# A change to a kernel

A Trainium2 kernel in Tile for eight cores. Each change is traced through the code before it is run; then its result is given, and at the end why.

## The inputs

From the reference program:

~~~python
kernel_name = 'mk_prb_d1_jaxref_r8_3ebd5c'
~~~

The reference program's inputs, by name, type and shape, before any split over the cores:

~~~text
L0_attn_hidden_states: bfloat16 [16, 512, 128]
L0_attn_Wq: bfloat16 [128, 128]
L0_attn_bq: bfloat16 [128]
L0_attn_Wk: bfloat16 [128, 128]
L0_attn_bk: bfloat16 [128]
L0_attn_Wv: bfloat16 [128, 128]
L0_attn_bv: bfloat16 [128]
L0_attn_Wo: bfloat16 [128, 128]
L0_attn_bo: bfloat16 [128]
L0_attn_rel_k: bfloat16 [41, 8]
L0_attn_rel_v: bfloat16 [41, 8]
L0_ffn_g1: bfloat16 [128]
L0_ffn_g2: bfloat16 [128]
L0_ffn_Wq: bfloat16 [128, 128]
L0_ffn_Wkc: bfloat16 [32, 128]
L0_ffn_Wvc: bfloat16 [32, 128]
L0_ffn_Wo: bfloat16 [128, 128]
L0_ffn_Wr: bfloat16 [8, 128]
L0_ffn_expert_bias: bfloat16 [8]
L0_ffn_sW1: bfloat16 [128, 128]
L0_ffn_sW2: bfloat16 [128, 128]
L0_ffn_sW3: bfloat16 [128, 128]
L0_ffn_eW1: bfloat16 [8, 128, 128]
L0_ffn_eW2: bfloat16 [8, 128, 128]
L0_ffn_eW3: bfloat16 [8, 128, 128]
~~~

## The kernel

This version passes the check below. Parts that the changes do not touch are left out, as marked.

~~~python
import numpy as np
import ml_dtypes
import concourse.tile as tile
import concourse.bass as bass
from concourse import mybir
F32 = mybir.dt.float32
F32R = mybir.dt.float32r
BF = mybir.dt.bfloat16
AF = mybir.ActivationFunctionType
OP = mybir.AluOpType
AX = mybir.AxisListType
BIG = 1e30
def input_shard_spec():
    return {"L0_attn_hidden_states": (("core_a", "core_b", "hbm"), None, None)}
def _consts():
# ... lines 16 to 43 left out
    mbd = np.zeros((4, 4, 8, 32)); seli = np.zeros((4, 4, 8, 4, 32))
    for j in range(4):
        mbd[:, j, :, 3 - j::4] = 1
    for i in range(4):
        for d in range(8):
            seli[i, :, d, i, d] = 1
    c["mbd"] = mbd.reshape(128, 32); c["seli"] = seli.reshape(128, 128)
    return c
def kernel(tc, ins, outs):
    nc = tc.nc
    V, A, G, T = nc.vector, nc.scalar, nc.gpsimd, nc.tensor
    def full(t):
        return t[tuple(slice(None) for _ in t.shape)]
# ... lines 57 to 60 left out
    names = ["ident", "sel", "mr0", "ind", "ohk", "ohv", "mbd", "seli"]
# ... lines 62 to 66 left out
    from contextlib import ExitStack
    RT32 = float(np.sqrt(32.0))
    with ExitStack() as es:
        P1 = es.enter_context(tc.sbuf_pool(name="p1", bufs=1))
        PA = es.enter_context(tc.sbuf_pool(name="pa", bufs=2))
        DP = es.enter_context(tc.tile_pool(name="dp", bufs=1, space=bass.MemoryType.DRAM))
        cur = {}
        def ring(shape, dt=F32, name="S"):
            return cur["ps"].tile(shape, dt, name=name, tag="S", bufs=cur["nS"])
        def misc(shape, dt=F32, name="M"):
            return cur["ps"].tile(shape, dt, name=name, tag="M", bufs=cur["nM"])
        def avb(shape, name):
            return cur["ps"].tile(shape, F32, name=name, tag="AV", bufs=1)
        def mm(out, lhsT, rhs, start, stop=True, **k):
            T.matmul(out, lhsT=lhsT, rhs=rhs, start=start, stop=stop, skip_group_check=True, **k)
# ... lines 82 to 88 stand in the diff
        ID, IDF, MQ = C["ident"], CF[:, 0:128], CF[:, 128:640]
        def load(ap, shape, name, eng=nc.sync):
            t = P1.tile(shape, BF, name=name)
            eng.dma_start(out=t[:], in_=ap)
            return t
        nc.scalar.dma_start(out=CF[:], in_=cf_d[:, :])
        nc.scalar.dma_start(out=CB[:], in_=cb_d[:, :])
        fWq = load(F_("Wq"), [128, 128], "fWq")
        fWkc = load(F_("Wkc"), [32, 128], "fWkc")
        g12 = P1.tile([128, 2], BF, name="g12")
        nc.sync.dma_start(out=g12[:, 0:1], in_=F_("g1").unsqueeze(1))
        fWvc = load(F_("Wvc"), [32, 128], "fWvc")
        fWo = load(F_("Wo"), [128, 128], "fWo")
        aWq = load(A_("Wq"), [128, 128], "aWq")
        aWk = load(A_("Wk"), [128, 128], "aWk")
# ... lines 104 to 109 left out
        nc.sync.dma_start(out=cols[:, 0:1], in_=A_("bq").unsqueeze(1))
        nc.sync.dma_start(out=cols[:, 1:2], in_=A_("bk").unsqueeze(1))
        rk41 = load(rk, [41, 8], "rk41")
        rv41 = load(rv, [41, 8], "rv41")
        bvb = P1.tile([128, 128], BF, name="bvb")
        nc.sync.dma_start(out=bvb[:], in_=A_("bv").partition_broadcast(128))
        rvb = P1.tile([128, 2, 8], BF, name="rvb")
        nc.sync.dma_start(out=rvb[:], in_=bass.AP(rvt, 0, [[0, 128], [320, 2], [1, 8]]))
        aWo = load(A_("Wo"), [128, 128], "aWo")
        bob = P1.tile([128, 128], BF, name="bob")
        nc.sync.dma_start(out=bob[:], in_=A_("bo").partition_broadcast(128))
        nc.sync.dma_start(out=g12[:, 1:2], in_=F_("g2").unsqueeze(1))
        fWr = load(F_("Wr"), [8, 128], "fWr")
        ebb = P1.tile([128, 8], BF, name="ebb")
        nc.sync.dma_start(out=ebb[:], in_=F_("expert_bias").partition_broadcast(128))
        Wn = {}
        for n in ("1", "3", "2"):
            t = P1.tile([128, 9, 128], BF, name="Wn" + n)
# ... lines 128 to 134 stand in the diff
        A.activation(out=wup[:], in_=neg[:, 0:1], func=AF.Exp)
# ... lines 136 to 143 stand in the diff
            V.tensor_copy(out=VF[:, 1, :, 32 * s:32 * s + 32],
# ... lines 145 to 153 stand in the diff
        nmr = P1.tile([128, 8], F32, name="nmr")
        xnb = P1.tile([128, 8, 128], BF, name="xnb", tag="xnb")
        nx = P1.tile([128, 8, 128], F32, name="nx")
        g12f = P1.tile([128, 2], F32, name="g12f")
        V.tensor_copy(out=g12f[:, 0:1], in_=g12[:, 0:1])
        nh = P1.tile([128, 1024], BF, name="nh")
        nl = P1.tile([128, 1024], BF, name="nl")
        xnT = P1.tile([128, 1024], BF, name="xnT")
        for b in range(2):
            sl, cl = slice(4 * b, 4 * b + 4), slice(512 * b, 512 * b + 512)
            for t in range(4 * b, 4 * b + 4):
                V.bn_stats(out=st[:, t, :], in_=X[:, t, :])
            for t in range(4 * b, 4 * b + 4):
                V.bn_aggr(out=mv[:, t, :], in_=st[:, t, :])
            V.tensor_scalar(out=vv[:, b, 0, :], in0=mv[:, sl, 1], scalar1=1e-5, scalar2=None, op0=OP.add)
            V.tensor_scalar(out=vv[:, b, 1, :], in0=mv[:, sl, 1], scalar1=1.0 + 1e-6, scalar2=1e-11, op0=OP.mult, op1=OP.add)
            vf = vv[:, b].rearrange("p a b -> p (a b)")
            pw0 = G.tensor_tensor(out=vf, in0=vf, in1=neg[:, 0:8], op=OP.pow)
            V.scalar_tensor_tensor(out=nmr[:, sl], in0=mv[:, sl, 0], scalar=-1.0, in1=vv[:, b, 0, :], op0=OP.mult, op1=OP.mult)
            ptr = misc([128, 4, 128])
            for t in range(4):
                V.tensor_scalar(out=nx[:, 4 * b + t, :], in0=X[:, 4 * b + t, :], scalar1=mv[:, 4 * b + t, 0:1],
                                scalar2=vv[:, b, 1, t:t + 1], op0=OP.subtract, op1=OP.mult)
                T.transpose(ptr[:, t, :], nx[:, 4 * b + t, :], IDF)
            A.activation(out=nh[:, cl], in_=ptr[:].rearrange("p a b -> p (a b)"), func=AF.Identity, scale=g12f[:, 0:1])
            V.scalar_tensor_tensor(out=nl[:, cl], in0=ptr[:].rearrange("p a b -> p (a b)"), scalar=g12f[:, 0:1], in1=nh[:, cl],
                                   op0=OP.mult, op1=OP.subtract)
        ptw = misc([128, 8, 128], BF)
# ... lines 182 to 207 stand in the diff
        WvT = P1.tile([128, 128], BF, name="WvT")
        WoT = P1.tile([128, 128], BF, name="WoT")
        SELQ = P1.tile([128, 512], BF, name="SELQ")
        D = P1.tile([128, 1], F32, name="D")
        bqk = P1.tile([128, 8], F32, name="bqk")
        WqTx = P1.tile([128, 512], BF, name="WqTx")
        WkTx = P1.tile([128, 512], BF, name="WkTx")
        Qn = P1.tile([128, 2, 4, 512], BF, name="Qn")
        Kn = P1.tile([128, 2, 4, 512], BF, name="Kn")
        MT = P1.tile([128, 128 * 8], BF, name="MT")
        MR = P1.tile([128, 160], BF, name="MR")
        ML = P1.tile([128, 160], BF, name="ML")
        Va = P1.tile([128, 16, 17, 16], BF, name="Va")
        BV = P1.tile([128, 2, 16, 8], F32, name="BV")
        xn = P1.tile([128, 8, 128], F32, name="xn", tag="xn")
        RS = {}
        def late_memsets():
            with tc.issue_after(pw0.ins):
                late_memsets_()
        def late_memsets_():
            G.memset(rkrep[:], 0.0)
            G.memset(TB[:], 0.0)
            G.memset(Va[:], 0.0)
            G.memset(Va[:, :, 0:16, 8:9], 1.0)
            for i in range(2):
                G.memset(rwt[i][:], 0.0)
            for i in range(NRS):
                G.memset(rst[i][:], 0.0)
            for t in range(8):
                G.tensor_scalar(out=xn[:, t, :], in0=X[:, t, :], scalar1=mv[:, t, 0:1], scalar2=vv[:, t // 4, 0, t % 4:t % 4 + 1],
                                op0=OP.subtract, op1=OP.mult)
        def xnt(b):
            ptb = misc([128, 4, 128], BF)
            for t in range(4 * b, 4 * b + 4):
                A.activation(out=xnb[:, t, :], in_=X[:, t, :], func=AF.Identity, scale=vv[:, b, 0, t % 4:t % 4 + 1], bias=nmr[:, t:t + 1])
                T.transpose(ptb[:, t % 4, :], xnb[:, t, :], ID)
            A.copy(out=xnT[:, 512 * b:512 * b + 512], in_=ptb[:].rearrange("p a b -> p (a b)"))
        def selw():
            cf = P1.tile([128, 2], F32, name="cf_")
            V.tensor_copy(out=cf[:], in_=cols[:, 2:4])
            V.tensor_tensor(out=D[:], in0=cf[:, 0:1], in1=cf[:, 1:2], op=OP.subtract)
            V.scalar_tensor_tensor(out=SELQ[:], in0=C["mr0"], scalar=D[:], in1=C["sel"], op0=OP.mult, op1=OP.add)
            pwk = misc([128, 512])
            mm(pwk[:], aWk[:], C["sel"], True)
            A.copy(out=WkTx[:], in_=pwk[:])
            pwq = misc([128, 512])
            mm(pwq[:], aWq[:], SELQ[:], True)
            A.copy(out=WqTx[:], in_=pwq[:])
        def selb():
            pb = misc([128, 16])
            for hg in range(4):
                mm(pb[:, hg:hg + 1], SELQ[:, hg * 128:hg * 128 + 128], cols[:, 0:1], hg == 0)
            for hg in range(4):
                mm(pb[:, 4 + hg:5 + hg], C["sel"][:, hg * 128:hg * 128 + 128], cols[:, 1:2], False, False)
                mm(pb[:, 4 + hg:5 + hg], C["sel"][:, hg * 128:hg * 128 + 128], cols[:, 3:4], False)
            V.tensor_copy(out=bqk[:], in_=pb[:, 0:8])
        def qk(b, hg, k):
            pq = misc([128, 512])
            mm(pq[:], (WkTx if k else WqTx)[:, hg * 128:hg * 128 + 128], xnT[:, b * 512:b * 512 + 512], True)
            if k:
                V.scalar_tensor_tensor(out=Kn[:, b, hg, :], in0=pq[:], scalar=bqk[:, 4 + hg:5 + hg], in1=C["ind"], op0=OP.add, op1=OP.add)
            else:
                V.scalar_tensor_tensor(out=Qn[:, b, hg, :], in0=pq[:], scalar=bqk[:, hg:hg + 1], in1=MQ, op0=OP.add, op1=OP.mult)
        def reltabs():
            V.tensor_copy(out=rkrep[:, :, 0:8], in_=rk41[:].unsqueeze(1).to_broadcast([41, 4, 8]))
            pt_ = misc([128, 70])
            mm(pt_[:], rkrep[:].rearrange("p a b -> p (a b)"), C["ohk"][0:41, :], True)
            for g in range(4):
                V.tensor_copy(out=TB[32 * g:32 * g + 32, g, :], in_=pt_[32 * g:32 * g + 32, :])
            pf_ = misc([128, 4, 8])
            for m in range(4):
                mm(pf_[:, m, :], C["ohv"][0:41, m * 128:m * 128 + 128], rv41[:], m == 0)
            ft = P1.tile([128, 4, 8], BF, name="ft")
            V.tensor_copy(out=ft[:], in_=pf_[:])
            fd = DP.tile([512, 8], BF, name="fd")
            nc.sync.dma_start(out=fd[:].rearrange("(m p) d -> p m d", p=128), in_=ft[:])
            fdt = fd[:].tensor
            nc.sync.dma_start(out=MT[:], in_=bass.AP(fdt, 0, [[8, 128], [1, 1024]]))
            nc.sync.dma_start(out=MR[:], in_=bass.AP(fdt, 128 * 8, [[8, 128], [1, 160]]))
            nc.sync.dma_start(out=ML[:], in_=bass.AP(fdt, 275 * 8, [[8, 128], [1, 160]]))
        def wts1():
            p_ = misc([128, 4, 128], BF)
            T.transpose(p_[:, 0, :], aWv[:], ID)
            T.transpose(p_[:, 1, :], fWo[:], ID)
            T.transpose(p_[:, 2, :], aWo[:], ID)
            T.transpose(p_[:, 3, 0:8], fWr[:], ID[0:8, 0:8])
            V.tensor_copy(out=WvT[:], in_=p_[:, 0, :])
            V.tensor_copy(out=WofT[:], in_=p_[:, 1, :])
            V.tensor_copy(out=WoT[:], in_=p_[:, 2, :])
            V.tensor_copy(out=WrT[:], in_=p_[:, 3, 0:8])
            for v in range(2):
                V.tensor_tensor(out=BV[:, v], in0=bvb[:].rearrange("p (h d) -> p h d", d=8),
                                in1=rvb[:, v, :].unsqueeze(1).to_broadcast([128, 16, 8]), op=OP.add)
        def vals(b):
            pvv = misc([128, 4, 128])
            for t in range(4):
                mm(pvv[:, t, :], xnT[:, (4 * b + t) * 128:(4 * b + t) * 128 + 128], WvT[:], t == 0)
# ... lines 305 to 331 stand in the diff
            def __call__(self):
                self.k += 1
                upto = len(self.items) * self.k // self.n
# ... lines 335 to 341 stand in the diff
                po = avb([128, 512], "po")
                for kt in range(4):
# ... lines 344 to 360 stand in the diff
        lg = P1.tile([128, 8, 8], F32, name="lg")
# ... lines 362 to 370 stand in the diff
                                       accum_out=ss[:, 0, t:t + 1])
            sl = slice(4 * b, 4 * b + 4)
            V.tensor_scalar(out=ss[:, 1, sl], in0=ss[:, 0, sl], scalar1=1 / 128.0, scalar2=1e-6, op0=OP.mult, op1=OP.add)
            G.tensor_tensor(out=ss[:, 1, sl], in0=ss[:, 1, sl], in1=neg[:, 0:4], op=OP.pow)
            if b == 0:
                V.tensor_copy(out=g12f[:, 1:2], in_=g12[:, 1:2])
            for t in range(4 * b, 4 * b + 4):
                G.tensor_scalar(out=nx[:, t, :], in0=X2[:, t, :], scalar1=ss[:, 1, t:t + 1], scalar2=None, op0=OP.mult)
        def res2(b):
            cl = slice(512 * b, 512 * b + 512)
            pt2 = misc([128, 4, 128])
            for t in range(4):
                T.transpose(pt2[:, t, :], nx[:, 4 * b + t, :], IDF)
            p2 = pt2[:].rearrange("p a b -> p (a b)")
            A.activation(out=nh[:, cl], in_=p2, func=AF.Identity, scale=g12f[:, 1:2])
            V.scalar_tensor_tensor(out=nl[:, cl], in0=p2, scalar=g12f[:, 1:2], in1=nh[:, cl], op0=OP.mult, op1=OP.subtract)
            pl = misc([128, 4, 8])
            for t in range(4):
                tok = slice(512 * b + 128 * t, 512 * b + 128 * t + 128)
                mm(pl[:, t, :], nh[:, tok], WrT[:], t == 0, False)
                mm(pl[:, t, :], nl[:, tok], WrT[:], False)
            V.tensor_tensor(out=lg[:, 4 * b:4 * b + 4, :], in0=pl[:], in1=ebb[:].unsqueeze(1).to_broadcast([128, 4, 8]), op=OP.add)
            for t in range(4 * b, 4 * b + 4):
                V.max(out=tk[:, t, :], in_=lg[:, t, :])
        def route():
            t1b = tk[:, :, 0:1].to_broadcast([128, 8, 8])
            t2b = tk[:, :, 1:2].to_broadcast([128, 8, 8])
            rt = P1.tile([128, 4, 8, 8], F32, name="rt")
            V.tensor_tensor(out=rt[:, 0], in0=lg[:], in1=t1b, op=OP.subtract)
            A.activation(out=rt[:, 1], in_=rt[:, 0], func=AF.Exp)
            rz = P1.tile([128, 6, 8], F32, name="rz")
            V.tensor_tensor(out=rz[:, 1, :].unsqueeze(2), in0=tk[:, :, 1:2], in1=tk[:, :, 0:1], op=OP.subtract)
            A.activation(out=rz[:, 1, :], in_=rz[:, 1, :], func=AF.Exp)
            V.tensor_reduce(out=rz[:, 0, :], in_=rt[:, 1], axis=AX.X, op=OP.add)
            V.reciprocal(out=rz[:, 0, :], in_=rz[:, 0, :])
            V.scalar_tensor_tensor(out=rz[:, 1, :], in0=rz[:, 1, :], scalar=-1.0, in1=rz[:, 0, :], op0=OP.add, op1=OP.mult)
            A.activation(out=rz[:, 1, :], in_=rz[:, 1, :], func=AF.Exp)
            V.tensor_scalar(out=rz[:, 2, :], in0=rz[:, 1, :], scalar1=1.0, scalar2=None, op0=OP.add)
            V.reciprocal(out=rz[:, 2, :], in_=rz[:, 2, :])
            V.tensor_tensor(out=rz[:, 3, :], in0=rz[:, 1, :], in1=rz[:, 2, :], op=OP.mult)
            V.tensor_tensor(out=rz[:, 4, :], in0=rz[:, 2, :], in1=rz[:, 3, :], op=OP.subtract)
            V.tensor_tensor(out=rt[:, 2], in0=lg[:], in1=t2b, op=OP.is_ge)
            V.tensor_tensor(out=rt[:, 2], in0=rt[:, 2], in1=rz[:, 3, :].unsqueeze(2).to_broadcast([128, 8, 8]), op=OP.mult)
            V.tensor_tensor(out=rt[:, 3], in0=lg[:], in1=t1b, op=OP.is_ge)
            V.tensor_tensor(out=rt[:, 3], in0=rt[:, 3], in1=rz[:, 4, :].unsqueeze(2).to_broadcast([128, 8, 8]), op=OP.mult)
            cmb = P1.tile([128, 64], BF, name="cmb")
            V.tensor_tensor(out=cmb[:].rearrange("p (e t) -> p t e", e=8), in0=rt[:, 2], in1=rt[:, 3], op=OP.add)
            pc = misc([64, 128], BF)
            T.transpose(pc[:], cmb[:], ID)
            cmT = P1.tile([64, 128], BF, name="cmT")
            V.tensor_copy(out=cmT[:], in_=pc[:])
            cd = DP.tile([64, 128], BF, name="cd")
            nc.sync.dma_start(out=cd[:], in_=cmT[:])
            for b in range(2):
                cbr = P1.tile([128, 8, 512], BF, name="CBR", tag=f"u{b + 1}")
                nc.sync.dma_start(out=cbr[:], in_=cd[:].rearrange("(e t) q -> e (t q)", e=8)[:, b * 512:b * 512 + 512].partition_broadcast(128))
                CBR.append(cbr)
        xb = P1.tile([128, 8, 128], F32, name="xb", tag="xn")
        def xbias():
            G.tensor_tensor(out=xb[:, 4:8], in0=X[:, 4:8], in1=bob[:].unsqueeze(1).to_broadcast([128, 4, 128]), op=OP.add)
            G.tensor_tensor(out=xb[:, 0:4], in0=X[:, 0:4], in1=bob[:].unsqueeze(1).to_broadcast([128, 4, 128]), op=OP.add)
            G.tensor_tensor(out=X2[:], in0=X2[:], in1=xb[:], op=OP.add)
        ob = P1.tile([128, 8, 128], BF, name="ob", tag="xnb")
        cpad = [P1.tile([128, 4, 4, 32], BF, name=f"cpad{i}") for i in range(2)]
# ... lines 435 to 568 stand in the diff
            n = (hi - lo) * 128
            every = P1.tile([128, 8, n], BF, name="every", tag=tag)
            with tc.collective(replica_groups=[list(range(8))], shared_outs=[every[:]], sems=1) as cc:
                (recv,) = cc.sems
                cc.remote_dma_broadcast_einops(every[:], ob[:, lo:hi, :].rearrange("p t e -> p (t e)"), remote_sem=recv,
                                               repeat="R p f -> S p R f")
                cc.wait_inc(recv, 16, acquire=[every[:]])
            b, q = lo // 4, lo % 4
            for r in range(8):
# ... lines 578 to 628 stand in the diff
~~~

## The check

Each version is built for the chip and then run in the instruction-level simulator with its race detector on. The run must end, and the outputs must be finite and agree with the reference within bounds. A version can fail by a data race, a semaphore race, a deadlock, NaN or inf, wrong values, a read of memory that it has not written, or a refusal by the build. The simulator fills memory that was never written with NaN and refuses most reads of bytes that still belong to an earlier tile. Tile gives a tile its slot at its first write; tiles of one tag take their slots in the order in which the code first writes them, while other ready work may be reordered; a deadlock over slots is found when the kernel is built.

## Change 1, to the kernel above

~~~diff
--- before.py
+++ after.py
@@ -82,7 +82,7 @@
         cur.update(ps=es.enter_context(tc.psum_pool(name="ps", bufs=1)), nS=2, nM=3)
         X = P1.tile([128, 8, 128], BF, name="X")
         for b in range(2):
-            nc.sync.dma_start(out=X[:, 4 * b:4 * b + 4, :], in_=x[b].rearrange("(q p) e -> p q e", p=128))
+            (nc.scalar if b else nc.sync).dma_start(out=X[:, 4 * b:4 * b + 4, :], in_=x[b].rearrange("(q p) e -> p q e", p=128))
         CF = P1.tile([128, 640], F32, name="CF")
         CB = P1.tile([128, w], BF, name="CB")
         C = {n: CB[:, offs[n][0]:offs[n][0] + offs[n][1]] for n in names}
@@ -128,7 +128,17 @@
             nc.sync.dma_start(out=t[:, 0:8, :], in_=F_("eW" + n).rearrange("e f d -> f e d"))
             nc.sync.dma_start(out=t[:, 8, :], in_=F_("sW" + n))
             Wn[n] = t
-        QKf = P1.tile([128, 4, 1024], BF, name="QKf", tag="u2")
+        Qs = P1.tile([97, 4, 1024], BF, name="Qs", tag="u2")
+        Ks = P1.tile([97, 1024], BF, name="Ks")
+        wsrc = P1.tile([128, 512], BF, name="wsrc")
+        V.memset(wsrc[:], 0.0)
+        V.memset(Ks[96:97], -198.0)
+        V.memset(Qs[96:97], 1.0)
+        def warm(n, rhs):
+            pj = ring([128, 512])
+            for _ in range(n):
+                mm(pj[:], wsrc[:, 0:128], rhs, True)
+        warm(22, wsrc[:])
         neg = P1.tile([128, 16], F32, name="neg")
         G.memset(neg[:], -0.5)
         wup = P1.tile([128, 1], F32, name="wup")
@@ -136,8 +146,6 @@
         zf = P1.tile([128, 128], F32, name="zf")
         G.memset(zf[:], 0.0)
         G.memset(zf[:, 64:96], 1.0)
-        b35 = P1.tile([128, 1], F32, name="b35")
-        G.memset(b35[:], -35.0)
         VF = P1.tile([128, 2, 8, 128], F32R, name="VF", tag="u1")
         V.tensor_copy(out=VF[:, 0], in_=zf[:].unsqueeze(1).to_broadcast([128, 8, 128]))
         for s in range(4):
@@ -145,9 +153,9 @@
                           in_=(zf[:, 64:96] if s == 3 else zf[:, 0:32]).unsqueeze(1).to_broadcast([128, 8, 32]))
         rkrep = P1.tile([41, 4, 32], BF, name="rkrep")
         TB = P1.tile([128, 4, 70], BF, name="TB")
-        rwt = [P1.tile([128, 16, 101], BF, name=f"rw{i}") for i in range(2)]
+        rwt = [P1.tile([128, 4, 4, 101], BF, name=f"rw{i}") for i in range(2)]
         NRS = 3
-        rst = [P1.tile([128, 16, 192], BF, name=f"rs{i}") for i in range(NRS)]
+        rst = [P1.tile([128, 16 * 288 + 96], BF, name=f"rs{i}") for i in range(NRS)]
         st = P1.tile([128, 8, 6], F32, name="st")
         mv = P1.tile([128, 8, 2], F32, name="mv")
         vv = P1.tile([128, 2, 2, 4], F32, name="vv")
@@ -182,26 +190,33 @@
         T.transpose(ptw[:, 0, :], fWq[:], ID)
         T.transpose(ptw[:, 1, 0:32], fWkc[:], ID[0:32, 0:32])
         T.transpose(ptw[:, 2, 0:32], fWvc[:], ID[0:32, 0:32])
-        WqfT = P1.tile([128, 128], BF, name="WqfT")
-        WkTr = P1.tile([128, 4, 32], BF, name="WkTr")
+        WqTr = P1.tile([128, 4, 3, 32], BF, name="WqTr")
+        WkTr = P1.tile([128, 3, 32], BF, name="WkTr")
         WvfT = P1.tile([128, 32], BF, name="WvfT")
-        V.tensor_copy(out=WqfT[:], in_=ptw[:, 0, :])
-        V.tensor_copy(out=WkTr[:], in_=ptw[:, 1, 0:32].unsqueeze(1).to_broadcast([128, 4, 32]))
+        V.tensor_copy(out=WkTr[:], in_=ptw[:, 1, 0:32].unsqueeze(1).to_broadcast([128, 3, 32]))
+        V.tensor_copy(out=WqTr[:], in_=ptw[:, 0, :].rearrange("p (h d) -> p h d", h=4).unsqueeze(2).to_broadcast([128, 4, 3, 32]))
         V.tensor_copy(out=WvfT[:], in_=ptw[:, 2, 0:32])
-        for b in range(2):
+        def fproj(b, h):
             cl = slice(512 * b, 512 * b + 512)
-            for k, wt in ((1, WkTr[:].rearrange("p a b -> p (a b)")), (0, WqfT[:])):
-                pq = misc([128, 512])
-                mm(pq[:], wt, nh[:, cl], True, False)
-                mm(pq[:], wt, nl[:, cl], False)
-                A.copy(out=QKf[:, 2 * k, cl], in_=pq[:])
-                V.tensor_tensor(out=QKf[:, 2 * k + 1, cl], in0=pq[:], in1=QKf[:, 2 * k, cl], op=OP.subtract)
-        pv = misc([128, 8, 32])
-        for t in range(8):
-            mm(pv[:, t, :], nh[:, t * 128:t * 128 + 128], WvfT[:], t == 0, False)
-            mm(pv[:, t, :], nl[:, t * 128:t * 128 + 128], WvfT[:], False)
-        V.tensor_copy(out=VF[:, 0, :, 0:32], in_=pv[:])
-        V.tensor_copy(out=VF[:, 1, :, 32:64], in_=pv[:])
+            wt = WkTr[:] if h < 0 else WqTr[:, h]
+            dst = Ks[:, cl] if h < 0 else Qs[:, h, cl]
+            lo = 32 if h < 0 else 64
+            pq = misc([96, 512])
+            mm(pq[:], wt.rearrange("p a b -> p (a b)"), nh[:, cl], True, False)
+            mm(pq[:], wt.rearrange("p a b -> p (a b)"), nl[:, cl], False)
+            A.copy(out=dst[0:96], in_=pq[:])
+            V.tensor_tensor(out=dst[lo:lo + 32], in0=pq[lo:lo + 32], in1=dst[lo:lo + 32], op=OP.subtract)
+        def fvals(b):
+            pv = misc([128, 4, 32])
+            for t in range(4):
+                cl = slice(512 * b + t * 128, 512 * b + t * 128 + 128)
+                mm(pv[:, t, :], nh[:, cl], WvfT[:], t == 0, False)
+                mm(pv[:, t, :], nl[:, cl], WvfT[:], False)
+            V.tensor_copy(out=VF[:, 0, 4 * b:4 * b + 4, 0:32], in_=pv[:])
+            V.tensor_copy(out=VF[:, 1, 4 * b:4 * b + 4, 32:64], in_=pv[:])
+        for h in (-1, 0, 1):
+            fproj(0, h)
+        fvals(0)
         WT = {n: P1.tile([128, 9, 128], BF, name="WT" + n) for n in ("1", "3", "2")}
         WofT = P1.tile([128, 128], F32, name="WofT")
         WrT = P1.tile([128, 8], BF, name="WrT")
@@ -305,27 +320,29 @@
             for v in range(2):
                 V.tensor_tensor(out=Va[:, 8 * b + v:8 * b + 8:2, 0:16, 0:8], in0=pvv[:].rearrange("p t (h d) -> p t h d", d=8),
                                 in1=BV[:, v].unsqueeze(1).to_broadcast([128, 4, 16, 8]), op=OP.add)
-        def near(b, qt, hg):
-            rw = rwt[(b * 4 + qt) % 2]
+        def near(b, hg, qt):
+            u = 4 * b + hg
+            rw = rwt[u % 2]
             pr_ = misc([128, 280])
             mm(pr_[:], Qn[:, b, hg, qt * 128:qt * 128 + 128], TB[:].rearrange("p a b -> p (a b)"), True)
-            (A.copy if b == 0 else V.tensor_copy)(out=rw[:, 4 * hg:4 * hg + 4, 0:70], in_=pr_[:].rearrange("p (a b) -> p a b", a=4))
-            if hg == 3:
-                rd = DP.tile([128, 1616], BF, name=f"rd{b}{qt}")
-                nc.sync.dma_start(out=rd[:], in_=rw[:].rearrange("p a b -> p (a b)"))
-                rs = rst[(b * 4 + qt) % NRS]
-                RS[b, qt] = rs
+            (A.copy if u < 2 else V.tensor_copy)(out=rw[:, qt, :, 0:70], in_=pr_[:].rearrange("p (a b) -> p a b", a=4))
+            if qt == 3:
+                rd = DP.tile([128, 1616], BF, name=f"rd{u}")
+                nc.sync.dma_start(out=rd[:], in_=rw[:].rearrange("p a b c -> p (a b c)"))
+                rs = RS[u] = rst[u % NRS]
+                rsv = rs[:, 0:16 * 288].rearrange("p (a c) -> p a c", c=288)
                 for i in range(4):
                     src = bass.AP(rd[:].tensor, 32 * i * 1616 + 31, [[1615, 32], [101, 16], [1, 70]])
-                    nc.sync.dma_start(out=rs[32 * i:32 * i + 32, :, 32 * i + 13:32 * i + 83], in_=src)
+                    nc.sync.dma_start(out=rsv[32 * i:32 * i + 32, :, 96 + 32 * i + 13:96 + 32 * i + 83], in_=src)
         def moew(n, lo, hi):
             pa = misc([128, 8, 128], BF)
             for e in range(lo, hi):
                 T.transpose(pa[:, e - lo, :], Wn[n][:, e, :], ID)
             A.copy(out=WT[n][:, lo:hi, :], in_=pa[:, 0:hi - lo, :])
         from functools import partial as F
-        pre = [F(xnt, 0), selw, selb, late_memsets] + [F(qk, 0, hg, k) for hg in range(4) for k in (0, 1)]
-        pre += [reltabs] + [F(near, 0, 0, hg) for hg in range(4)] + [wts1, F(vals, 0)] + [F(near, 0, 1, hg) for hg in range(4)]
+        pre = [F(fproj, 0, 2), F(fproj, 0, 3), F(xnt, 0), selw, selb, F(qk, 0, 0, 0), late_memsets, reltabs]
+        pre += [F(near, 0, 0, qt) for qt in range(4)] + [F(fproj, 1, h) for h in (-1, 0, 1, 2, 3)] + [F(fvals, 1)]
+        pre += [F(qk, 0, 0, 1), F(qk, 0, 1, 0)] + [F(near, 0, 1, qt) for qt in range(4)] + [F(qk, 0, 1, 1), wts1, F(vals, 0)]
         class Filler:
             def __init__(self, items, slots):
                 self.items, self.n, self.k, self.done = items, slots, 0, 0
@@ -335,7 +352,7 @@
                 while self.done < upto:
                     self.items[self.done]()
                     self.done += 1
-        OT = P1.tile([128, 1024], F32, name="OT")
+        OA = P1.tile([128, 8, 4, 32], F32, name="OA")
         fill = Filler(pre, 16)
         for b in range(2):
             for pr in range(2):
@@ -344,17 +361,22 @@
                     s = ring([128, 2, 512])
                     for j in range(2):
                         h = 2 * pr + j
-                        hs, ks, qs = slice(32 * h, 32 * h + 32), slice(b * 512 + kt * 128, b * 512 + kt * 128 + 128), slice(b * 512, b * 512 + 512)
-                        for i, (kp, qp) in enumerate(((2, 0), (2, 1), (3, 0))):
-                            mm(s[:, j, :], QKf[hs, kp, ks], QKf[hs, qp, qs], i == 0, i == 2)
-                    p = PA.tile([128, 2, 512], F32R, name="pfx", tag="pt", bufs=8)
-                    A.activation(out=p[:], in_=s[:], func=AF.Exp, scale=1.0 / RT32, bias=b35[:])
+                        mm(s[:, j, :], Ks[:, b * 512 + kt * 128:b * 512 + kt * 128 + 128], Qs[:, h, b * 512:b * 512 + 512], True)
+                    p = PA.tile([128, 2, 512], F32R, name="pfx", tag="pt", bufs=5)
+                    A.activation(out=p[:], in_=s[:], func=AF.Exp, scale=1.0 / RT32)
                     for j in range(2):
                         mm(po[:], VF[:, j, b * 4 + kt, :], p[:, j, :], kt == 0 and j == 0, kt == 3 and j == 1)
                     fill()
-                rl = PA.tile([64, 512], F32, name="rl")
-                V.reciprocal(out=rl[:], in_=po[64:128, :])
-                V.tensor_tensor(out=OT[64 * pr:64 * pr + 64, b * 512:b * 512 + 512], in0=po[0:64, :], in1=rl[:], op=OP.mult)
+                pe_ = PA.tile([128, 512], F32, name="pe_")
+                V.tensor_copy(out=pe_[:], in_=po[:])
+                pt3 = misc([128, 4, 128])
+                for t in range(4):
+                    T.transpose(pt3[:, t, :], pe_[:, 128 * t:128 * t + 128], IDF)
+                rl = PA.tile([128, 4, 2], F32, name="rl")
+                V.reciprocal(out=rl[:], in_=pt3[:, :, 64:128:32])
+                V.tensor_tensor(out=OA[:, 4 * b:4 * b + 4, 2 * pr:2 * pr + 2, :],
+                                in0=pt3[:, :, 0:64].rearrange("p t (h d) -> p t h d", h=2),
+                                in1=rl[:].unsqueeze(3).to_broadcast([128, 4, 2, 32]), op=OP.mult)
         X2 = P1.tile([128, 8, 128], F32, name="X2")
         ss = P1.tile([128, 2, 8], F32, name="ss")
         junk = P1.tile([128, 128], F32, name="junk")
@@ -362,9 +384,14 @@
         tk = P1.tile([128, 8, 8], F32, name="tk")
         CBR = []
         def res(b):
+            po2 = misc([128, 4, 128])
+            for t in range(4):
+                T.transpose(po2[:, t, :], OA[:, 4 * b + t].rearrange("p h d -> p (h d)"), IDF)
+            OT = PA.tile([128, 4, 128], F32, name="OT", tag="pe_")
+            A.copy(out=OT[:], in_=po2[:])
             pw = misc([128, 4, 128])
             for t in range(4):
-                mm(pw[:, t, :], OT[:, b * 512 + t * 128:b * 512 + t * 128 + 128], WofT[:], t == 0)
+                mm(pw[:, t, :], OT[:, t, :], WofT[:], t == 0)
             V.tensor_tensor(out=X2[:, 4 * b:4 * b + 4, :], in0=pw[:], in1=xn[:, 4 * b:4 * b + 4, :], op=OP.add)
             for t in range(4 * b, 4 * b + 4):
                 V.scalar_tensor_tensor(out=junk[:], in0=X2[:, t, :], scalar=1.0, in1=X2[:, t, :], op0=OP.mult, op1=OP.mult,
@@ -435,134 +462,124 @@
         for i in range(2):
             G.memset(cpad[i][:], 0.0)
         LA = P1.tile([128, 8, 16], F32, name="LA")
-        acc = P1.tile([128, 4, 128], F32, name="acc")
-        qcs, cms, ptl = {}, {}, {}
-        def sub_max(b, qt, gp):
-            if gp == 0:
-                cms[b, qt] = PA.tile([128, 16], F32, name="cm")
-            cm = cms[b, qt]
-            rs = RS[b, qt]
-            q0 = qt * 128
-            lo, hi = max(0, q0 - 32), min(512, q0 + 160)
-            n = (hi - lo) // 2
-            s = ring([128, 2, 512])
-            for hg in range(4):
-                for j in range(2):
-                    g = 2 * gp + j
-                    mm(s[:, j, hg * n:hg * n + n], Qn[32 * g:32 * g + 32, b, hg, q0:q0 + 128],
-                       Kn[32 * g:32 * g + 32, b, hg, lo:hi:2], hg == 0, False)
-            for j in range(2):
-                g = 2 * gp + j
-                mm(s[:, j, 0:4 * n].rearrange("p (a n) -> p a n", a=4), ID,
-                   rs[:].rearrange("p (a g) k -> p a g k", g=4)[:, :, g, lo - q0 + 32:hi - q0 + 32:2], False)
-                V.tensor_reduce(out=cm[:].rearrange("p (hg g) -> p hg g", g=4)[:, :, g],
-                                in_=s[:, j, 0:4 * n].rearrange("p (a n) -> p a n", a=4), axis=AX.X, op=OP.max)
-        def set_c(b, qt, off):
-            cp = cpad[(4 * b + qt) % 2]
-            V.tensor_scalar(out=cp[:, :, :, 24], in0=cms[b, qt][:].rearrange("p (hg g) -> p hg g", g=4),
-                            scalar1=-1.0, scalar2=-off, op0=OP.mult, op1=OP.add)
+        PD = P1.tile([128, 4, 16, 168], BF, name="PD")
+        qcs, cms, xes = {}, {}, {}
+        def sub_max(u, g):
+            b, hg = u // 4, u % 4
+            if g == 0:
+                cms[u] = PA.tile([128, 4, 4], F32, name="cm")
+            rs = RS[u]
+            s = misc([128, 4, 96])
+            for qt in range(4):
+                q0 = qt * 128
+                lo = min(max(q0 - 32, 0), 320)
+                mm(s[:, qt, :], Qn[32 * g:32 * g + 32, b, hg, q0:q0 + 128], Kn[32 * g:32 * g + 32, b, hg, lo:lo + 192:2], qt == 0, False)
+            for qt in range(4):
+                q0 = qt * 128
+                lo = min(max(q0 - 32, 0), 320)
+                k0, k1 = max(q0 - 32, 0), min(q0 + 160, 512)
+                base = (qt * 4 + g) * 288 + 96 + k0 - q0 + 32
+                mm(s[:, qt, (k0 - lo) // 2:(k1 - lo) // 2], ID, rs[:, base:base + k1 - k0:2], False)
+            V.tensor_reduce(out=cms[u][:, :, g], in_=s[:], axis=AX.X, op=OP.max)
+        def set_c(u, off):
+            b, hg = u // 4, u % 4
+            cp = cpad[u % 2]
+            V.tensor_scalar(out=cp[:, :, :, 24], in0=cms[u][:], scalar1=-1.0, scalar2=-off, op0=OP.mult, op1=OP.add)
             pc_ = misc([128, 4, 128])
-            for hg in range(4):
-                mm(pc_[:, hg, :], cp[:, hg].rearrange("p a b -> p (a b)"), ID, hg == 0)
-            qc = PA.tile([128, 4, 128], BF, name="qc")
-            qcs[b, qt] = qc
-            V.tensor_tensor(out=qc[:], in0=pc_[:], in1=Qn[:, b, :, qt * 128:qt * 128 + 128], op=OP.add)
-        def prep(b, qt):
-            return [F(sub_max, b, qt, 0), F(sub_max, b, qt, 1), F(set_c, b, qt, 55.0)]
-        def scores(b, qt, kt, gp):
-            qc, rs = qcs[b, qt], RS[b, qt]
-            if gp == 0:
-                ptl[b, qt, kt] = PA.tile([128, 4, 4, 128], BF, name="pt", tag="pt", bufs=8)
-            pt = ptl[b, qt, kt]
-            s = ring([128, 2, 4, 128])
-            for hg in range(4):
-                for j in range(2):
-                    g = 2 * gp + j
-                    mm(s[:, j, hg, :], Kn[32 * g:32 * g + 32, b, hg, kt * 128:kt * 128 + 128],
-                       qc[32 * g:32 * g + 32, hg, :], hg == 0, abs(kt - qt) > 1)
-            for j in range(2):
-                for hg in range(4):
-                    h = 4 * hg + 2 * gp + j
-                    if kt == qt:
-                        mm(s[:, j, hg, :], rs[:, h, 32:160], ID, False)
-                    elif kt == qt - 1:
-                        mm(s[96:128, j, hg, 0:32], rs[0:32, h, 0:32], ID[0:32, 0:32], False, tile_position=(0, 96))
-                    elif kt == qt + 1:
-                        mm(s[0:32, j, hg, 96:128], rs[96:128, h, 160:192], ID[96:128, 96:128], False, tile_position=(96, 0))
-            A.activation(out=pt[:, 2 * gp:2 * gp + 2], in_=s[:], func=AF.Exp)
+            for qt in range(4):
+                mm(pc_[:, qt, :], cp[:, qt].rearrange("p a b -> p (a b)"), ID, qt == 0)
+            qc = qcs[u] = PA.tile([128, 512], BF, name="qc")
+            V.tensor_tensor(out=qc[:], in0=pc_[:].rearrange("p a b -> p (a b)"), in1=Qn[:, b, hg, :], op=OP.add)
+        def unit(u, items):
+            b, hg = u // 4, u % 4
+            fill = Filler(items, 8)
+            qc, rs = qcs[u], RS[u]
+            xt = avb([128, 512], "xt")
+            def av(kt, pt):
+                n1 = 128 * (kt + 1)
+                for v, q0, q1 in ((1, 0, n1), (0, n1, 512)):
+                    for g in range(4):
+                        h = 4 * hg + g
+                        if q1 > q0:
+                            mm(xt[32 * g:32 * g + 32, q0:q1], Va[:, 2 * (4 * b + kt) + v, h:h + 2, :].rearrange("p a b -> p (a b)"),
+                               pt[:, g, q0:q1], kt == 0 and v == 1, False, tile_position=(0, 32 * g))
+            prev = None
+            for kt in range(4):
+                pt = PA.tile([128, 4, 512], BF, name="pt", tag="pt", bufs=5)
+                for gp in range(2):
+                    s = ring([128, 2, 512])
+                    for j in range(2):
+                        g = 2 * gp + j
+                        mm(s[:, j, :], Kn[32 * g:32 * g + 32, b, hg, kt * 128:kt * 128 + 128], qc[32 * g:32 * g + 32, :], True, False)
+                    for j in range(2):
+                        g = 2 * gp + j
+                        def rel(qt, c, q0, q1):
+                            base = (qt * 4 + g) * 288 + 96 + c
+                            mm(s[:, j, qt * 128 + q0:qt * 128 + q1], rs[:, base:base + 128], ID[:, q0:q1], False)
+                        rel(kt, 32, 0, 128)
+                        if kt < 3:
+                            rel(kt + 1, -96, 0, 20)
+                        if kt > 0:
+                            rel(kt - 1, 160, 108, 128)
+                    A.activation(out=pt[:, 2 * gp:2 * gp + 2, :], in_=s[:], func=AF.Exp)
+                    if gp == 0 and prev is not None:
+                        av(*prev)
+                    fill()
+                q0 = max(0, kt * 128 - 20)
+                q1 = min(512, kt * 128 + 148)
+                G.tensor_copy(out=PD[:, kt, 4 * hg:4 * hg + 4, q0 - kt * 128 + 20:q1 - kt * 128 + 20], in_=pt[:, :, q0:q1])
+                prev = (kt, pt)
+            av(*prev)
+            if hg == 0:
+                xes[b] = PA.tile([128, 4, 512], BF, name="xe")
+            V.tensor_copy(out=xes[b][:, hg, :], in_=xt[:])
         def tail(b, qt):
             st_ = {}
-            def av(kt):
-                if kt == 0:
-                    st_["xt"] = avb([128, 4, 128], "xt")
-                xt = st_["xt"]
-                var = 0 if kt < qt else 1
-                for hg in range(4):
-                    for g in range(4):
-                        mm(xt[32 * g:32 * g + 32, hg, :], Va[:, 2 * (4 * b + kt) + var, 4 * hg + g:4 * hg + g + 2, :].rearrange("p a b -> p (a b)"),
-                           ptl[b, qt, kt][:, g, hg, :], kt == 0 and hg == 0, False, tile_position=(0, 32 * g))
+            t_ = 4 * b + qt
             def band():
                 bd = misc([128, 16, 32])
-                st_["bd"] = bd
                 first = [True] * 4
-                pv4 = ptl[b, qt, qt][:].rearrange("p a b q -> p (a b) q")
-                sets = [(pv4, i, jj, MT, 124 - 4 * (8 * i + jj)) for jj in range(8) for i in range(4)]
-                l = [(ptl[b, qt, qt - 1][:].rearrange("p a b q -> p (a b) q"), 0, jj, ML, 124 - 4 * jj - 108) for jj in range(0, 5)] if qt > 0 else []
-                r = [(ptl[b, qt, qt + 1][:].rearrange("p a b q -> p (a b) q"), 3, jj, MR, 124 - 4 * (24 + jj)) for jj in range(3, 8)] if qt < 3 else []
+                sets = [(qt, 20 + 4 * (8 * i + jj), i, jj, MT, 124 - 4 * (8 * i + jj)) for jj in range(8) for i in range(4)]
+                l = [(qt - 1, 148 + 4 * jj, 0, jj, ML, 124 - 4 * jj - 108) for jj in range(0, 5)] if qt > 0 else []
+                r = [(qt + 1, 4 * (jj - 3), 3, jj, MR, 124 - 4 * (24 + jj)) for jj in range(3, 8)] if qt < 3 else []
                 for k in range(5):
                     sets += l[k:k + 1] + r[k:k + 1]
-                for pv_, i, jj, mt, s0 in sets:
-                    qq = 32 * i + 4 * jj
-                    mm(bd[32 * i:32 * i + 32, :, 4 * jj:4 * jj + 4], mt[:, 8 * s0:8 * s0 + 32], pv_[:, :, qq:qq + 4],
+                for kt, col, i, jj, mt, s0 in sets:
+                    mm(bd[32 * i:32 * i + 32, :, 4 * jj:4 * jj + 4], mt[:, 8 * s0:8 * s0 + 32], PD[:, kt, :, col:col + 4],
                        first[i], False, tile_position=(0, 32 * i))
                     first[i] = False
-                u4 = PA.tile([128, 16, 32], BF, name="u4")
-                st_["u4"] = u4
+                u4 = st_["u4"] = PA.tile([128, 16, 32], BF, name="u4")
                 V.tensor_tensor(out=u4[:], in0=bd[:], in1=C["mbd"].unsqueeze(1).to_broadcast([128, 16, 32]), op=OP.mult)
             def comp():
-                xt, u4 = st_["xt"], st_["u4"]
+                u4 = st_["u4"]
+                xc = misc([128, 4, 128])
                 for i in range(4):
                     for g in range(4):
-                        mm(xt[32 * g:32 * g + 32, :, 32 * i:32 * i + 32], C["seli"][:, 32 * i:32 * i + 32],
-                           u4[:, 4 * g:4 * g + 4, :], False, tile_position=(0, 32 * g))
-                xe = PA.tile([128, 4, 128], BF, name="xe")
-                st_["xe"] = xe
-                V.tensor_copy(out=xe[:], in_=xt[:])
+                        mm(xc[32 * g:32 * g + 32, :, 32 * i:32 * i + 32], C["seli"][:, 32 * i:32 * i + 32],
+                           u4[:, g:16:4, :], i == 0, False, tile_position=(0, 32 * g))
+                xf = st_["xf"] = PA.tile([128, 4, 128], BF, name="xf")
+                V.tensor_tensor(out=xf[:], in0=xc[:], in1=xes[b][:, :, qt * 128:qt * 128 + 128], op=OP.add)
             def norm():
-                xe = st_["xe"]
+                xf = st_["xf"]
                 pn = misc([128, 16, 32], BF)
                 for hg in range(4):
-                    T.transpose(pn[:, 4 * hg:4 * hg + 4, :].rearrange("p a b -> p (a b)"), xe[:, hg, :], ID)
-                t_ = 4 * b + qt
+                    T.transpose(pn[:, 4 * hg:4 * hg + 4, :].rearrange("p a b -> p (a b)"), xf[:, hg, :], ID)
                 V.tensor_copy(out=LA[:, t_, :], in_=pn[:, :, 8])
                 ra = PA.tile([128, 16], F32, name="ra")
                 V.reciprocal(out=ra[:], in_=LA[:, t_, :])
-                an = PA.tile([128, 16, 8], BF, name="an")
-                st_["an"] = an
+                an = st_["an"] = PA.tile([128, 16, 8], BF, name="an")
                 V.tensor_tensor(out=an[:], in0=pn[:, :, 0:8], in1=ra[:].unsqueeze(2).to_broadcast([128, 16, 8]), op=OP.mult)
             def back():
                 pa_ = misc([128, 128], BF)
                 T.transpose(pa_[:], st_["an"][:].rearrange("p a b -> p (a b)"), ID)
-                aT = PA.tile([128, 128], BF, name="aT")
-                st_["aT"] = aT
+                aT = st_["aT"] = PA.tile([128, 128], BF, name="aT")
                 V.tensor_copy(out=aT[:], in_=pa_[:])
             def wo():
-                t_ = 4 * b + qt
                 pw_ = misc([128, 128])
                 mm(pw_[:], st_["aT"][:], WoT[:], True)
-                if b == 0:
-                    V.tensor_tensor(out=acc[:, qt, :], in0=pw_[:], in1=X2[:, t_, :], op=OP.add)
-                else:
-                    V.tensor_tensor(out=ob[:, t_, :], in0=pw_[:], in1=X2[:, t_, :], op=OP.add)
-            return [F(av, 0), F(av, 1), F(av, 2), F(av, 3), band, comp, norm, back, wo]
-        def block(b, qt, items):
-            fill = Filler(items, 8)
-            for kt in range(4):
-                for gp in range(2):
-                    scores(b, qt, kt, gp)
-                    fill()
+                V.tensor_tensor(out=X2[:, t_, :], in0=pw_[:], in1=X2[:, t_, :], op=OP.add)
+            return [band, comp, norm, back, wo]
         def mix(*lists):
-            n = sum(len(l) for l in lists)
             keyed = [((i + 0.5) / len(l), k, f) for k, l in enumerate(lists) for i, f in enumerate(l)]
             return [f for _, _, f in sorted(keyed, key=lambda t: (t[0], t[1]))]
         def gather(lo, hi, tag):
@@ -578,51 +595,50 @@
                 nc.sync.dma_start(
                     out=outs[0][2 * r + b].rearrange("(q p) e -> p q e", p=128)[:, q:q + hi - lo, :],
                     in_=every[:, r, :].rearrange("p (t e) -> p t e", t=hi - lo))
-        for f in prep(0, 0):
+        def prep(u):
+            return [F(sub_max, u, g) for g in range(4)] + [F(set_c, u, 55.0)]
+        def ops(u):
+            return [F(qk, u // 4, u % 4, 0), F(qk, u // 4, u % 4, 1)] + [F(near, u // 4, u % 4, qt) for qt in range(4)]
+        for f in prep(0):
             f()
-        e0 = [F(near, 0, 2, hg) for hg in range(4)] + [F(res, 0), F(res, 1), xbias, F(xnt, 1)]
-        e1 = [F(near, 0, 3, hg) for hg in range(4)] + [F(res2, 0)] + [F(qk, 1, hg, k) for hg in range(4) for k in (0, 1)]
-        e2 = [F(res2, 1), route, F(vals, 1)] + [F(near, 1, 0, hg) for hg in range(4)]
-        e3 = [F(moew, "1", 0, 8), F(moew, "3", 0, 8), F(moew, "2", 0, 8)] + [F(near, 1, 1, hg) for hg in range(4)]
-        block(0, 0, mix(prep(0, 1), e0))
-        block(0, 1, mix(tail(0, 0), prep(0, 2), e1))
-        block(0, 2, mix(tail(0, 1), prep(0, 3), e2))
-        block(0, 3, mix(tail(0, 2), e3))
-        PM = es.enter_context(tc.sbuf_pool(name="pm", bufs=3))
-        moew("1", 8, 9)
-        moew("3", 8, 9)
-        moew("2", 8, 9)
-        for f in tail(0, 3):
-            f()
-        for b in range(2):
+        extra = {0: [F(res, 0), F(res, 1), xbias, F(xnt, 1)], 1: [F(res2, 0), F(res2, 1), route], 2: [F(vals, 1), F(moew, "1", 0, 8)],
+                 3: [F(moew, "3", 0, 8), F(moew, "2", 0, 8)]}
+        for u in range(8):
+            lists = []
+            if u < 7:
+                lists.append(prep(u + 1))
+            if u < 6:
+                lists.append(ops(u + 2))
+            if u in extra:
+                lists.append(extra[u])
+            if u > 3:
+                lists.append(tail(0, u - 4))
+            unit(u, mix(*lists))
+        for n in ("1", "3", "2"):
+            moew(n, 8, 9)
+        def moe(b, items):
+            fill = Filler(items, 9)
             tok = slice(b * 512, b * 512 + 512)
             pm = avb([128, 4, 128], "pm")
             for i, e in enumerate((8, 0, 1, 2, 3, 4, 5, 6, 7)):
                 ab = ring([128, 2, 512])
                 mm(ab[:, 0, :], WT["1"][:, e, :], nh[:, tok], True)
                 mm(ab[:, 1, :], WT["3"][:, e, :], nh[:, tok], True)
-                sa = PM.tile([128, 512], BF, name="sa")
-                A.activation(out=sa[:], in_=ab[:, 0, :], func=AF.Silu)
-                h = PM.tile([128, 512], BF, name="h")
-                V.tensor_tensor(out=h[:], in0=ab[:, 1, :], in1=sa[:], op=OP.mult)
+                hm = PA.tile([128, 3, 512], BF, name="hm", tag="pt", bufs=5)
+                sa = hm[:, 0, :]
+                A.activation(out=sa, in_=ab[:, 0, :], func=AF.Silu)
+                h = hm[:, 1, :]
+                V.tensor_tensor(out=h, in0=ab[:, 1, :], in1=sa, op=OP.mult)
                 if e < 8:
-                    h2 = PM.tile([128, 512], BF, name="h2")
-                    (G if e % 2 else V).tensor_tensor(out=h2[:], in0=h[:], in1=CBR[b][:, e, :], op=OP.mult)
+                    h2 = hm[:, 2, :]
+                    (G if e % 2 else V).tensor_tensor(out=h2, in0=h, in1=CBR[b][:, e, :], op=OP.mult)
                     h = h2
                 for t in range(4):
                     mm(pm[:, t, :], h[:, t * 128:t * 128 + 128], WT["2"][:, e, :], i == 0 and t == 0, i == 8)
-            if b == 0:
-                V.tensor_tensor(out=ob[:, 0:4, :], in0=pm[:], in1=acc[:], op=OP.add)
-            else:
-                V.tensor_tensor(out=X2[:, 4:8, :], in0=pm[:], in1=X2[:, 4:8, :], op=OP.add)
-        for f in prep(1, 0):
-            f()
+                fill()
+            V.tensor_tensor(out=ob[:, 4 * b:4 * b + 4, :], in0=pm[:], in1=X2[:, 4 * b:4 * b + 4, :], op=OP.add)
+        tails = [tail(1, qt) for qt in range(4)]
+        moe(0, mix(tails[0], tails[1], tails[2], tails[3]))
         gather(0, 4, "u1")
-        block(1, 0, mix(prep(1, 1), [F(near, 1, 2, hg) for hg in range(4)]))
-        block(1, 1, mix(tail(1, 0), prep(1, 2), [F(near, 1, 3, hg) for hg in range(4)]))
-        block(1, 2, mix(tail(1, 1), prep(1, 3)))
-        block(1, 3, mix(tail(1, 2)))
-        gather(4, 7, "u2")
-        for f in tail(1, 3):
-            f()
-        gather(7, 8, "u3")
+        moe(1, [])
+        gather(4, 8, "u2")
~~~

### Trace

1. Hunks in diff order.
   - X's second half moves to the scalar queue.
   - QKf becomes Qs [97,4,1024] (tag u2) plus Ks [97,1024]. wsrc, two row memsets and `warm` (ring) are added.
   - b35 goes.
   - rwt is reshaped and rst grows to 4704 columns.
   - The projection loop becomes `fproj`/`fvals` (misc).
   - `near` is indexed by unit, and `pre` is reordered.
   - The first attention is rewritten: one matmul per score, bufs 5, pe_, pt3, OA.
   - `res` transposes OA.
   - The second attention is recast into `unit`, `tail` and `moe`, with PD, xe, xf and hm. The gathers shrink to two, on u1 and u2.

2. X's load. Two HWDGE queues write disjoint slices of X, and bn_stats for each b reads its own slice. Tile places the semaphores. No conflict.

3. PSUM space. The ring is two buffers of [128,2,512] fp32, 4 KiB each, so four banks. M has three banks and AV one, eight in all. `warm`, the [96,512] projections, pt3, xc and `s = misc([128,4,96])` each fit a bank. The new tiles add no tag.

4. Operands of `fproj`. `V.tensor_tensor(out=dst[lo:lo + 32], in0=pq[lo:lo + 32], in1=dst[lo:lo + 32]` has one PSUM and one SBUF input. Starts are 32 for keys and 64 for queries. The Trainium skill permits at most one PSUM tensor input on VectorE, and this has one. Key bands are hi, lo, hi; query bands are hi, hi, lo. The sum of products is hi·hi + lo·hi + hi·lo, the old three terms. Row 96 gives -198 × 1, and -198/√32 = -35.0, replacing b35. The algebra holds.

5. Who writes Qs before each read? Writers are `V.memset(Qs[96:97], 1.0)` for row 96, and `A.copy(out=dst[0:96], in_=pq[:])` in `fproj(b, h)` for rows 0–95 of head h, columns 512b to 512b+511. Before the attention loop, `for h in (-1, 0, 1): fproj(0, h)` and `fvals(0)` run. Everything else comes from `pre` through the Filler.

6. Contents of `pre` by index: 0 fproj(0,2), 1 fproj(0,3), 2 xnt(0), 3 selw, 4 selb, 5 qk, 6 late_memsets, 7 reltabs, 8–11 near of unit 0, 12 fproj(1,-1), 13 fproj(1,0), 14 fproj(1,1), 15 fproj(1,2), 16 fproj(1,3), 17 fvals(1), 18–19 qk, 20–23 near of unit 1, 24 qk, 25 wts1, 26 vals(0). That is 27 items, and `fill = Filler(pre, 16)`.

7. First trips. `upto = len(self.items) * self.k // self.n`. For b=0, pr=0 the heads are 0 and 1, already projected. After four calls upto = 27·4//16 = 6, so fproj(0,2) and fproj(0,3) have been emitted. b=0, pr=1 reads heads 2 and 3, which are written.

8. Middle trip, b=1, pr=0, kt=0. Eight calls have passed: 27·8//16 = 216//16 = 13. Items 0–12 are emitted, the last being fproj(1,-1). So Ks[0:96, 512:1024] exists. The score line is `mm(s[:, j, :], Ks[:, b * 512 + kt * 128:...], Qs[:, h, b * 512:b * 512 + 512], True)` with h = 0 and 1. It reads Qs[0:97, 0, 512:1024]. Its writer, fproj(1,0), is item 13, and fproj(1,1) is item 14.

9. Can `fill()` come first? It stands after the exponential and the AV matmuls of that trip. The ninth call raises upto to 27·9//16 = 15, emitting items 13 and 14 after the read. Tile's dependencies follow code order, so these become writes after a read, and no reordering may move them ahead of it. At kt=0, both score matmuls read 96 rows that nothing wrote.

10. Does anything else fill those bytes? Qs is the first tile on tag u2, and CBR and `every` take that slot later. The only other write into Qs is row 96. The bytes therefore hold the simulator's NaN fill, and no earlier tile owns the slot. The tile as a whole has been written, so the printed code gives the build no reason to refuse it.

11. Onward from that read. NaN in the moving operand makes s NaN for both j. `A.activation(out=p[:], in_=s[:], func=AF.Exp, scale=1.0 / RT32)` writes NaN, and `mm(po[:], VF[:, j, b * 4 + kt, :], p[:, j, :], ...)` accumulates it. It passes through pe_, pt3 and OA to X2 for b=1.

12. A second fault from the same count: fvals(1) is item 17, emitted at call 11 (27·11//16 = 18). The AV matmuls of b=1, pr=0, kt = 0 to 2 read VF's head columns while they still hold zf's zeros. That alone would give wrong values.

13. PD edges. Trip kt writes columns from q0 - 128kt + 20. For kt=1 that is 0 to 168, in full; for kt=0 columns 0–19 stay unwritten. `band`'s right list reads kt = qt+1, never kt=0. The left list reads kt = qt-1 ≤ 2, columns 148–167, which are written.

14. rst padding. `rel(kt - 1, 160, 108, 128)` reaches column 384 of a 288-wide block. For block 15 the end is 15·288 + 384 = 4704, exactly the width, and late_memsets zeroes all of it.

15. Slot tags. CBR takes u1 and u2 in `route`, after the first attention's reads. `gather(0, 4, "u1")` follows moe(0), and `gather(4, 8, "u2")` follows moe(1). hm follows pt under one tag with five slots, and each tile's readers precede the tile that reuses its slot. No cycle of waits shows.

16. SBUF space. Growth is rst 9,792 B, PD 21,504, Ks 2,048, wsrc 1,024, xe and xf about 8,192. Against it stand pt's -12,288, acc's -2,048 and pm's -9,216. The printed tiles come to roughly 208 KB (decimal) against about 213 KB usable. Some tiles are left out, so the total stays open, but the printed lines show no overflow.

17. Weighing. The certain fault on every schedule is the read of Qs for b=1 at the ninth trip, five items too early in the filler. It is a read of never-written rows, and the simulator's fill makes it NaN at the score matmul and its exponential; the refusal rule concerns an earlier tile's bytes, which these are not. VF's zeros come second and are masked by it. The forecast is that NaN is reported on the way, with a report of the unwritten read as the nearest alternative.

Verdict before the run: it produces NaN or inf (chance of passing: 3 in 100).

### Result

The version read memory that it had not written, or went out of bounds.

~~~text
concourse.bass_interp.WorkerFailure: Worker process crashed during simulation: 1 (exit code 1), 2 (exit code 1), 3 (exit code 1), 4 (exit code 1), 5 (exit code 1), 6 (exit code 1), 7 (exit code 1), 8 (exit code 1)
Worker 1 raised RuntimeError: Attempt to read data for sbuf tensor Qs_159 (id: 29) accessed memory that's partially uninitialized
(The other workers' errors are in this exception's `raised`, and on stderr.)
~~~

## Trying a fix

Steps 8 to 12 found it: "Qs_159 ... partially uninitialized" is the ninth trip's read of Qs. Four items, fvals(1) included, must lie within `pre`'s first 13. Read likewise out of turn, PD gets batch 1's heads in unit 4 before tail(0, 1..3)'s bands read batch 0's.

~~~diff
--- before.py
+++ after.py
@@ -342,5 +342,5 @@
         from functools import partial as F
         pre = [F(fproj, 0, 2), F(fproj, 0, 3), F(xnt, 0), selw, selb, F(qk, 0, 0, 0), late_memsets, reltabs]
-        pre += [F(near, 0, 0, qt) for qt in range(4)] + [F(fproj, 1, h) for h in (-1, 0, 1, 2, 3)] + [F(fvals, 1)]
+        pre += [F(fproj, 1, h) for h in (-1, 0, 1)] + [F(fvals, 1), F(fproj, 1, 2), F(fproj, 1, 3)] + [F(near, 0, 0, qt) for qt in range(4)]
         pre += [F(qk, 0, 0, 1), F(qk, 0, 1, 0)] + [F(near, 0, 1, qt) for qt in range(4)] + [F(qk, 0, 1, 1), wts1, F(vals, 0)]
         class Filler:
@@ -549,5 +549,5 @@
                        first[i], False, tile_position=(0, 32 * i))
                     first[i] = False
-                u4 = st_["u4"] = PA.tile([128, 16, 32], BF, name="u4")
+                u4 = st_["u4"] = PA.tile([128, 16, 32], BF, name="u4", tag="u4", bufs=4)
                 V.tensor_tensor(out=u4[:], in0=bd[:], in1=C["mbd"].unsqueeze(1).to_broadcast([128, 16, 32]), op=OP.mult)
             def comp():
@@ -612,6 +612,10 @@
             if u in extra:
                 lists.append(extra[u])
+            if u == 4:
+                tails0 = [tail(0, qt) for qt in range(4)]
+                for tl in tails0:
+                    tl.pop(0)()
             if u > 3:
-                lists.append(tail(0, u - 4))
+                lists.append(tails0[u - 4])
             unit(u, mix(*lists))
         for n in ("1", "3", "2"):
~~~

Items 8 to 11 become fproj(1, -1), fproj(1, 0), fproj(1, 1) and fvals(1), inside the 13 emitted before trip nine; heads 2 and 3 are items 12 and 13, before trip thirteen. Batch 0's four bands now precede unit 4's PD writes. Four u4 slots add 2,048 bytes per partition; the printed tiles leave about 5 KB. Other faults in the recast second attention, hidden until now, remain the main risk. Chance of passing: 77 in 100.

The patched version passed the check.

The pass confirms that the patched order of `pre` ends the refused read of Qs, and that four u4 slots fit in SBUF and build. No run had the `pre` hunk without the hunks for PD and u4, so the need for those is argued from the code, not proven; the patched version was not run on a chip. The patch cures the fault. It gives up interleaving batch 0's bands with units 4 to 7. The batch 1 items could instead stand beside `fvals(0)`, before the attention loop.

## Why change 1 failed

A producer emitted after its reader cannot feed it, since dependencies follow code order. The rule that decides comes from the filler's item count and from the message. The old projection loop covered both b before any attention, which protected these lines.

PD needs the same rule in reverse: in a buffer without a b index, the second batch may write bytes only after the first batch's last reader of those bytes is emitted. The change emitted one batch 0 tail per unit from unit 4 on, while unit 4 already wrote heads 0 to 3 of PD for b=1. Before the change each `band` read `ptl`, keyed by b, qt and kt.

On a chip (not run) leftover SBUF bytes would enter the scores, so results would be wrong there too.

The trace in hindsight. The cause was right: steps 6 to 9 decided it. False steps:
- 5: its list of writers leaves out `V.tensor_tensor(out=dst[lo:lo + 32]`, which rewrites rows 64 to 95 of Qs; it stands in the same `fproj`, so the cause does not change.
- 10: "The tile as a whole has been written": rows 0 to 95 of the b=1 columns were not.
- 14: "For block 15 the end is 15·288 + 384 = 4704": that call has qt at most 2, so block 11, 3552; the largest end is 4576.
- 17: "NaN is reported on the way": the read itself was refused, so step 11's chain never ran. "The refusal rule concerns an earlier tile's bytes" is too narrow: the message refuses bytes that nothing wrote.
- 17: "five items too early in the filler": with 13 items emitted, heads 0 and 1 (items 13 and 14) come one and two items late; five is the count for `fvals(1)`, item 17.

Step 12's VF fault is real, and the patched version mends it by placing `fvals(1)` at item 11. Step 13 checked PD's edges but missed that PD has no b index; the failing run stopped before that could show, and the patched version emits all four bands before unit 4. Reaching simulation settles space, which step 16 estimated over left-out lines, and build-time deadlock.

To carry over. When straight-line producers become filler items, compute from the item count which are emitted before each consumer's first trip. Where one buffer serves both batches, check for each byte that the earlier batch's last reader is emitted before the later batch's first write to it.
